# A change to a kernel

A Trainium2 kernel in Tile. Each change is traced through the code before it is run; then its result is given, and at the end why.

## The kernel

This version passes the check below. Parts that the changes do not touch are left out, as marked.

~~~python
from contextlib import ExitStack
import numpy as np
import concourse.bass as bass
import concourse.tile as tile
from concourse import mybir
from concourse._compat import with_exitstack
F32 = mybir.dt.float32
F32R = mybir.dt.float32r
BF16 = mybir.dt.bfloat16
U8 = mybir.dt.uint8
AF = mybir.ActivationFunctionType
ALU = mybir.AluOpType
AX = mybir.AxisListType
P = 128
B, S, D = 16, 64, 2048
T = B * S
NC = D // P
CTX = 1601
K_TOP = 38
# ... lines 20 to 22 left out
E, R = 8, 16
HALF = T // 2
HB = B // 2
CK = 4
REST = CTX - S
CUT = 53
# ... lines 29 to 34 stand in the diff
BIG = float(np.finfo(np.float32).max)
GONE = float(np.finfo(np.float32).min)
PAD = -3.0e38
C_ID, C_COS, C_SIN, C_MASK, C_ONE, C_SHIFT = 0, 128, 192, 256, 320, 321
N_SHIFT = 390
N_CONST = C_SHIFT + N_SHIFT
# ... lines 41 to 71 left out
def block_kernel(ctx: ExitStack, tc: tile.TileContext, xT, cT, cst, cw, gamma, beta,
# ... lines 73 to 75 left out
    const = ctx.enter_context(tc.tile_pool(name="const", bufs=1))
    big = ctx.enter_context(tc.tile_pool(name="big", bufs=1))
    psj = ctx.enter_context(tc.tile_pool(name="psj", bufs=4, space=PSUM))
    psa = ctx.enter_context(tc.tile_pool(name="psa", bufs=4, space=PSUM))
    dram = ctx.enter_context(tc.tile_pool(name="dram", bufs=1, space=bass.MemoryType.DRAM))
    def bank(name):
        return psa.tile([P, 512], F32, tag="psa", name=name)
    def jbank(name):
        return psj.tile([P, 512], F32, tag="psj", name=name)
    mean_w = const.tile([P, P], F32, name="mean_w")
    nc.vector.memset(mean_w, 1.0 / D)
    eps = const.tile([P, 1], F32, name="eps")
# ... lines 88 to 92 left out
    std0 = const.tile([P, T], F32, name="std0")
    rstds = const.tile([P, 2, HALF], F32, name="rstds")
    gate = const.tile([P, 2, NC, B], F32, name="gate")
    y_d = [dram.tile([NC, P, HALF], F32, name=f"y_d{h}") for h in range(2)]
    def crucial_any(ap, X, pooled):
        for b in range(B):
            h, b8 = divmod(b, HB)
            sel = ap.tile([P, NC, 72], F32, tag="sel", name=f"any_sel_{b}")
            for k in range(NC):
# ... lines 102 to 105 left out
                for r in range(4):
                    nc.vector.max(out=m8[:, r, :], in_=c)
                    nc.vector.match_replace(
                        out=c, in_to_replace=m8[:, r, :], in_values=c, imm_value=GONE)
                last = ap.tile([P, 72], F32, tag="last", name=f"any_last_{b}_{k}")
                nc.scalar.copy(last[:, :S], c[:, :S])
                nc.vector.max(out=last[:, S:], in_=c)
                nc.vector.match_replace(
                    out=sel[:, k, :], in_to_replace=last[:, S:], in_values=last, imm_value=GONE)
            mk = ap.tile([P, NC, S], U8, tag="mk", name=f"any_mk_{b}", bufs=1)
            nc.vector.tensor_scalar(mk, sel[:, :, :S], GONE, None, ALU.is_equal)
            nc.scalar.dma_start(out=m_rows(b), in_=mk)
            f = ap.tile([P, NC, S], F32, tag="f", name=f"any_f_{b}", bufs=1)
            for _ in pool_features(f, mk, X[h][:, :, b8 * S:(b8 + 1) * S], pooled[:, :, :, :, b]):
                pass
    def pool_features(f, mk, x, out):
        nc.vector.tensor_tensor(f, mk, x, ALU.mult)
        yield
        for side in range(2):
            for what, op in enumerate((ALU.max, ALU.add)):
# ... lines 126 to 132 stand in the diff
        quarter = cp.tile([P, P], BF16, name="quarter")
# ... lines 134 to 140 stand in the diff
            pm = bank(f"pm0_{h}")
            for k in range(NC):
                nc.tensor.matmul(pm, mean_w, X[h][:, k, :], start=(k == 0), stop=(k == NC - 1))
            nc.scalar.copy(mean0[:, cols], pm)
            yield
            pv = bank(f"pv0_{h}")
# ... lines 147 to 153 stand in the diff
            nc.scalar.activation(std0[:, cols], pv, AF.Sqrt, bias=eps)
            nc.vector.reciprocal(rstds[:, h, :], std0[:, cols])
            yield
            for k in range(NC):
                eng = nc.gpsimd if k % 2 else nc.vector
                eng.tensor_tensor(X[h][:, k, :], X[h][:, k, :], rstds[:, h, :], ALU.mult)
                yield
        def negated(dst, p, tmp, eng):
            eng.tensor_scalar(tmp, p, 0.0, 1.0 - BELOW, ALU.is_lt, ALU.mult)
            eng.tensor_scalar(tmp, tmp, -1.0, None, ALU.add)
# ... lines 164 to 177 stand in the diff
        def signs(out, c, bias, n=REST):
            nc.scalar.activation(junk[:, :n], c, AF.Sign, bias=bias, scale=BELOW, accum_out=out)
        def counts(out, cs, ps, nm):
            n = len(cs)
            y = cp.tile([P, 2, REST + 3], BF16, tag="cmp", name=f"cmp_{nm}", bufs=2)
            for i in range(n):
                nc.vector.tensor_scalar(y[:, i, :REST], cs[i], ps[i], None, ALU.is_gt)
            pc = bank(f"pc_{nm}")[:, :n * CUT].rearrange("p (i c) -> p i c", i=n)
            for j in range(REST // CUT):
# ... lines 187 to 198 stand in the diff
            d = small(g, f"d{nm}")
            nc.gpsimd.tensor_scalar(c, count, limit, None, ALU.is_le)
            nc.gpsimd.tensor_scalar(d, count, limit, None, ALU.is_gt)
            ca, db = small(g, f"ca{nm}", 2, n), small(g, f"db{nm}", 2, n)
            cb, db_ = (v.unsqueeze(2).unsqueeze(3).to_broadcast([P, G, 2, n]) for v in (c, d))
# ... lines 204 to 206 left out
            return ca
        def round1(g):
            b, k = divmod(g * G, NC)
# ... lines 210 to 224 stand in the diff
        def on_act(g):
            return g % (NC // G) != NC // G - 1
        def round3(g):
            b, k = divmod(g * G, NC)
            q = group.pop(g)
            cs, n3 = q["chosen"], batch[b]["n3"]
# ... lines 231 to 238 stand in the diff
            v = [cp.tile(shape[:2], F32, tag=f"pv{i}_{shape[1]}", name=f"pv{i}_{nm}", bufs=1)
                 for i in range(3)]
            eq, pr = (cp.tile(shape, F32, tag=f"pick{i}_{shape[1]}", name=f"pick{i}_{nm}", bufs=1)
                      for i in range(2))
            nc.vector.tensor_tensor(eq, icst[:, I_1:I_1 + n].unsqueeze(1).to_broadcast(shape),
                                    m.unsqueeze(2).to_broadcast(shape), ALU.is_equal)
            nc.vector.tensor_tensor(pr, eq, top, ALU.mult)
            nc.vector.tensor_reduce(v[0], pr, AX.X, ALU.add)
            nc.vector.tensor_scalar(v[2], m, 0.0, BIG, ALU.is_equal, ALU.mult)
            nc.vector.tensor_tensor(v[0], v[0], v[2], ALU.add)
            nc.vector.tensor_tensor(pr[:, :, 1:], eq[:, :, :n - 1], top[:, :, 1:], ALU.mult)
            nc.vector.tensor_reduce(v[1], pr[:, :, 1:], AX.X, ALU.add)
            return v[0], v[1]
        def end_batch(b):
            q = batch.pop(b)
            s1, s2, n3 = q["s1"], q["s2"], q["n3"]
            h, b8 = divmod(b, HB)
# ... lines 256 to 265 left out
            th, nxt = picked(m, q["top"][:, :, 0, :], 8, f"{b}")
# ... lines 267 to 271 left out
            yield
            mk = cp.tile([P, NC, S], U8, tag="mk", name=f"mk_{b}", bufs=2)
            nc.vector.tensor_tensor(mk, q["cand"], th.unsqueeze(2).to_broadcast([P, NC, S]),
                                    ALU.is_ge)
            nc.scalar.dma_start(out=m_rows(b), in_=mk)
            yield
            f = cp.tile([P, NC, S], F32, tag="f", name=f"f_{b}", bufs=1)
            yield from pool_features(f, mk, X[h][:, :, b8 * S:(b8 + 1) * S],
                                     pooled[:, :, :, :, b])
        def rest_of(b0, b1, J):
            nb = b1 - b0
            n, h = nb * NC, b0 // HB
            cols = slice(b0 * NC, b1 * NC)
            def t(shape, nm, dt=F32):
                return cp.tile(shape, dt, tag=f"r_{nm}", name=f"r_{nm}_{b0}", bufs=1)
            e8 = t([P, 8], "e8")
            nc.vector.max(out=e8, in_=enc[:, cols])
# ... lines 289 to 295 stand in the diff
                e = e8[:, j:j + 1]
                nc.vector.tensor_scalar(rowf[:, j, 0:1], e, -1.0, 0.0, ALU.add, ALU.max)
                nc.vector.tensor_scalar(rowf[:, j, 0:1], rowf[:, j, 0:1], float(P),
                                        icst[:, I_P:I_P + 1], ALU.mult, ALU.add)
            nc.vector.tensor_copy(row[:, :, 0], rowf[:, :, 0])
# ... lines 301 to 307 stand in the diff
            for j in range(J):
                ej = eq[:, j].rearrange("p b k -> p (b k)")
                nc.vector.tensor_scalar(ej, ids[:, cols], e8[:, j:j + 1], None, ALU.is_equal)
                nc.vector.tensor_tensor(tmp, ej, icst[:, I_ROW + b0 * NC:I_ROW + b1 * NC],
                                        ALU.mult)
                nc.vector.tensor_reduce(rowf[:, j, 1:2], tmp, AX.X, ALU.add)
# ... lines 314 to 316 left out
            eb = t([P, J, nb], "eb")
            nc.vector.tensor_reduce(eb, eq, AX.X, ALU.add)
            yield
            mine = t([P, nb, S], "wide")
            st = t([P, J, 2, S], "st")
            tc_ = slice(b0 * S, b1 * S)
            for j in range(J):
                for i, src in enumerate((mean0[:, tc_], rstds.rearrange("p h t -> p (h t)")[:, tc_])):
                    nc.vector.tensor_tensor(
                        mine, src.rearrange("p (b s) -> p b s", s=S),
                        eb[:, j].unsqueeze(2).to_broadcast([P, nb, S]), ALU.mult)
                    nc.vector.tensor_reduce(st[:, j, i], mine.rearrange("p b s -> p s b"), AX.X,
                                            ALU.add)
                yield
            nc.vector.tensor_tensor(xr, xr, st[:, :, 0], ALU.subtract)
            nc.vector.tensor_tensor(xr, xr, st[:, :, 1], ALU.mult)
# ... lines 333 to 341 stand in the diff
            na, nv = t([P, J], "na"), t([P, J], "nv")
            nc.vector.memset(w, 0.0)
            opts = top[:, :, :, :15]
            cut = S + ON_ACT
            for step in (8, 4, 2, 1):
                yield
# ... lines 348 to 355 stand in the diff
                nc.vector.tensor_scalar(cond, nv, K_TOP - step - ON_ACT / 2, None, ALU.is_le)
                nc.vector.scalar_tensor_tensor(w, cond, float(step), w, ALU.mult, ALU.add)
                if step > 1:
                    r = step - 1
                    nxt, alt = t([P, J, 2, r], f"opt{step}"), t([P, J, 2, r], f"alt{step}")
                    cb = cond.unsqueeze(2).unsqueeze(3).to_broadcast([P, J, 2, r])
                    nc.vector.tensor_tensor(nxt, opts[:, :, :, step:], cb, ALU.mult)
                    nc.vector.tensor_scalar(cond, cond, 0.0, None, ALU.is_equal)
                    nc.vector.tensor_tensor(alt, opts[:, :, :, :r], cb, ALU.mult)
                    nc.vector.tensor_tensor(nxt, nxt, alt, ALU.add)
# ... lines 366 to 374 stand in the diff
            yield
            f, vals = t([P, J, S], "f"), t([P, 2, 2, J], "vals")
            for _ in pool_features(f, mk, xr, vals):
                pass
            part = pooled[:, :, :, :, b0:b1].rearrange("p a s k b -> p (a s) b k")
            here = t([P, 4, nb, NC], "wide")
            for j in range(J):
                yield
                v4 = vals[:, :, :, j].rearrange("p a s -> p (a s)")
                nc.vector.tensor_tensor(
                    here.rearrange("p a b k -> p a (b k)"),
                    eq[:, j].rearrange("p b k -> p (b k)").unsqueeze(1).to_broadcast([P, 4, n]),
                    v4.unsqueeze(2).to_broadcast([P, 4, n]), ALU.mult)
                nc.vector.tensor_scalar(eq[:, j], eq[:, j], 0.0, None, ALU.is_equal)
                for a in range(4):
                    nc.vector.tensor_tensor(part[:, a], part[:, a], eq[:, j], ALU.mult)
                    nc.vector.tensor_tensor(part[:, a], part[:, a], here[:, a], ALU.add)
# ... lines 392 to 394 left out
            nc.vector.tensor_reduce(some, eb, AX.X, ALU.add)
            nc.vector.tensor_tensor(bad, bad, some, ALU.mult)
            for j in range(J):
                nc.vector.tensor_tensor(over, over, bad[:, j:j + 1], ALU.max)
        groups, per = B * NC // G, NC // G
        aside = []
        norms = {}
        def advance(gen, steps=1):
            for _ in range(steps):
                if next(gen, True) is True:
                    return True
            return False
        def pooling():
            for b in range(B):
                while b not in ended or norms[b // HB] is not None:
                    yield
                yield from end_batch(b)
# ... lines 412 to 448 stand in the diff
                if advance(gen):
                    aside.remove(gen)
    X = [big.tile([P, NC, HALF], F32, tag=f"half{h}", name=f"X{h}") for h in range(2)]
    m_d = dram.tile([B * P * NC + P, S], U8, name="m_d")
    def m_rows(b):
        return m_d[b * P * NC:(b + 1) * P * NC, :].rearrange("(p k) c -> p k c", k=NC)
    with tc.tile_pool(name="gate", bufs=1) as gp:
# ... lines 456 to 530 stand in the diff
    def split(hi, lo, src):
        nc.scalar.copy(hi, src)
        nc.vector.tensor_tensor(lo, src, hi.bitcast(F32), ALU.subtract)
    def weights(src, nm):
        raw = wp.tile([P, 512], F32, tag="raw", name=f"w_{nm}", bufs=4)
        nc.sync.dma_start(out=raw, in_=src)
        hi = wp.tile([P, 512], F32R, tag="hi", name=f"wh_{nm}")
        lo = wp.tile([P, 512], F32R, tag="lo", name=f"wl_{nm}")
        split(hi, lo, raw)
# ... lines 540 to 544 left out
    def operand(h, nm):
        return tuple(spool.tile([P, NC, HALF], F32R, tag=f"s{i}", name=f"s{i}_{nm}{h}")
                     for i in range(2))
    def project(wsrc, xs, nm, last=True):
        out = jbank(f"pp_{nm}")
        for c in range(NC // CK):
            hi, lo = weights(wsrc[:, c * 512:(c + 1) * 512], f"{nm}_{c}")
            for i in range(CK):
                k = c * CK + i
                cols = slice(i * P, (i + 1) * P)
# ... lines 555 to 603 stand in the diff
        nc.vector.tensor_tensor(t, mean, mean, ALU.mult)
        nc.vector.tensor_tensor(t, pv, t, ALU.subtract)
# ... lines 606 to 617 stand in the diff
    def split_heads(Q, xs):
        for k in range(NC):
            src = grouped(Q)[:, k // REPS, k % REPS // 2, :, k % 2, :]
            split(*(v[:, k, :].rearrange("p (b s) -> p b s", s=S) for v in xs), src)
    cosb, sinb = (csb[:, c:c + S].unsqueeze(1).to_broadcast([P, HB, S]) for c in (C_COS, C_SIN))
    maskb = csb[:, C_MASK:C_MASK + S].unsqueeze(1).to_broadcast([P, HB, S])
    def rotated(dst, p, nm):
        sw = tp.tile([P, HALF], F32, tag="ta", name=f"sw_{nm}")
        for i in range(4):
            j = i ^ 1
            nc.scalar.copy(sw[32 * i:32 * i + 32, :], p[32 * j:32 * j + 32, :])
        t = tp.tile([P, HALF], F32, tag="tb", name=f"t_{nm}")
        t, p, sw = (v.rearrange("p (b s) -> p b s", s=S) for v in (t, p, sw))
# ... lines 631 to 644 stand in the diff
                    w = weights(wk[k], f"k{h}_{k}")
                    for m in range(4):
                        cols = slice(m * P, (m + 1) * P)
                        product(pk[m], [v[:, cols] for v in w], x, first, last)
                if pv:
                    w = weights(wv[k], f"v{h}_{k}")
# ... lines 651 to 661 stand in the diff
            "p (k y b r s) -> p k y b r s", k=KP, y=2, b=HB, r=2)
    def queries(h, xs, kp, Q):
        for r in range(REPS):
            p = project(wq[kp * REPS + r], xs, f"q{h}_{kp}_{r}")
            rotated(grouped(Q)[:, kp, r // 2, :, r % 2, :], p, f"q{h}_{kp}_{r}")
    def attention(h, kp, Q, V, KT):
        pt = tp.tile([P, 2, 4, 2, P], F32, tag="pt", name=f"pt{h}_{kp}", bufs=1)
        for e in range(2):
            er = slice(64 * e, 64 * e + 64)
            for y in range(2):
                nm = f"{h}_{kp}_{e}_{y}"
                psc = bank(f"psc_{nm}").rearrange("p (b s) -> p b s", s=S)
                for b in range(HB):
                    tok = slice(b * S, (b + 1) * S)
                    nc.tensor.matmul(
                        psc[:, b, :], grouped(Q)[er, kp, y, b].rearrange("p r s -> p (r s)"),
                        KT[er, kp, tok], start=True, stop=True)
                sc = tp.tile([P, HB, S], F32, tag="sc", name=f"sc_{nm}")
                nc.vector.tensor_tensor(sc, psc, maskb, ALU.add)
                mx = tp.tile([P, HB], F32, tag="mx", name=f"mx_{nm}")
                nc.vector.tensor_reduce(mx, sc, AX.X, ALU.max)
                nc.vector.tensor_tensor(
                    sc, sc, mx.unsqueeze(2).to_broadcast([P, HB, S]), ALU.subtract)
                nc.scalar.activation(sc, sc, AF.Exp, scale=1.0 / 8)
                sm = tp.tile([P, HB], F32, tag="sm", name=f"sm_{nm}")
                nc.vector.tensor_reduce(sm, sc, AX.X, ALU.add)
                nc.vector.reciprocal(sm, sm)
                nc.gpsimd.tensor_tensor(
                    sc, sc, sm.unsqueeze(2).to_broadcast([P, HB, S]), ALU.mult)
                ppt = bank(f"ppt_{nm}").rearrange("p (b n) -> p b n", n=P)
                for i in range(4):
                    nc.tensor.transpose(
                        ppt[:, i, :], sc[:, 2 * i:2 * i + 2, :].rearrange("p b s -> p (b s)"),
                        ident)
                nc.scalar.copy(pt[:, e, :, y, :], ppt)
        for i2 in range(0, 4, 2):
            for b2 in range(2):
                br = slice(64 * b2, 64 * b2 + 64)
                po = bank(f"po{h}_{kp}_{i2}_{b2}").rearrange("p (i n) -> p i n", i=2)
                for e in range(2):
                    kv = 2 * kp + e
                    for i in range(2):
                        nc.tensor.matmul(po[64 * e:64 * e + 64, i, :],
                                         V[br, i2 + i, kv * HD:(kv + 1) * HD],
                                         pt[br, e, i2 + i, :, :], start=True, stop=True)
                for y in range(2):
                    dst = grouped(Q)[:, kp, y, 2 * i2 + b2:2 * i2 + b2 + 3:2]
                    nc.scalar.copy(dst.rearrange("p b r s -> p b (r s)"),
                                   po[:, :, y * P:(y + 1) * P])
    def oproj(h, xs, m, X2):
        yl = tp.tile([P, HALF], F32, tag="ta", name=f"yl{h}_{m}")
# ... lines 713 to 715 left out
    def norm3(h, X2):
        cols = slice(h * HALF, (h + 1) * HALF)
        mean, rstd = std0[:, cols], rstds[:, h, :]
        acc = tp.tile([P, HALF], F32, tag="acc0", name=f"acc3_{h}", bufs=1)
# ... lines 720 to 724 left out
        pm = bank(f"pm3_{h}")
        nc.tensor.matmul(pm, mean_w, acc, start=True, stop=True)
        nc.scalar.copy(mean, pm)
        nc.vector.tensor_tensor(mean0[:, cols], mean0[:, cols], mean, ALU.add)
        acc = tp.tile([P, HALF], F32, tag="acc1", name=f"acc4_{h}", bufs=1)
        for k in range(NC):
# ... lines 731 to 734 left out
            else:
                sq = tp.tile([P, HALF], F32, tag="tb", name=f"sq3_{h}_{k}")
                nc.scalar.activation(sq, x, AF.Square)
                nc.vector.tensor_tensor(acc, acc, sq, ALU.add)
        pv = bank(f"pv3_{h}")
        nc.tensor.matmul(pv, mean_w, acc, start=True, stop=True)
        nc.scalar.activation(rstd, pv, AF.Sqrt, bias=eps)
# ... lines 742 to 744 left out
            t = tp.tile([P, HALF], F32, tag="tb", name=f"xn_{h}_{k}")
# ... lines 746 to 752 left out
    def experts(h, xs):
        NT = HALF // P
        pg = bank(f"pg{h}")
        for k in range(NC):
            cols = slice(k * E, (k + 1) * E)
            product(pg[:E, :], [g[:, cols] for g in GW[:2]], (xs[0][:, k, :], xs[1][:, k, :]),
                    k == 0, k == NC - 1)
        lgT = tp.tile([P, HALF], F32, tag="ta", name=f"lgT{h}")
# ... lines 761 to 764 left out
        lg = tp.tile([P, NT, E + 6], F32, name=f"lg{h}", tag="lg", bufs=1)
# ... lines 766 to 768 left out
        two = tp.tile([P, NT, 8], F32, name=f"two{h}", tag="two", bufs=1)
# ... lines 770 to 774 left out
        for t in range(NT):
            nc.vector.match_replace(out=sel[:, t, :], in_to_replace=two[:, t, :],
                                    in_values=lg[:, t, :], imm_value=GONE)
# ... lines 778 to 786 left out
        wx = tp.tile([P, NT, E, R], F32, name=f"wx{h}", tag="ta")
# ... lines 788 to 794 left out
        low = tp.tile([P, HALF], F32, tag="tb", name=f"low{h}")
# ... lines 796 to 798 left out
        both = tp.tile([P, 2, HALF], F32R, tag="pt", name=f"parts{h}", bufs=1)
        parts = both[:, 0, :], both[:, 1, :]
        split(*parts, low)
        return parts
    def ffn(h, xs, X2, low):
        cols = slice(h * HALF, (h + 1) * HALF)
        for m in range(NC):
            if m % 4 == 0:
                w = weights(lb[:, m * P:(m + 4) * P], f"lb{h}_{m}")
            p = project(bw[m], xs, f"b{h}_{m}", last=False)
            lc = slice(m % 4 * P, (m % 4 + 1) * P)
            product(p, [v[:, lc] for v in w], low, False, True)
            res = tp.tile([P, HALF], F32, tag="ta", name=f"res_{h}_{m}")
            nc.vector.scalar_tensor_tensor(
                res, p, BB[:, m:m + 1], X2[:, m, :], ALU.add, ALU.add)
            nc.vector.tensor_tensor(res, res, mean0[:, cols], ALU.add)
# ... lines 815 to 828 stand in the diff
        attention(0, kp, Q0, V, KT)
    xs = operand(1, "x")
    split_half(X[1], xs)
    Q1 = new_half(1, "Q")
    for kp in range(KP):
        queries(1, xs, kp, Q1)
    V, KT = keys_values(1, xs, False)
    xs = operand(0, "o")
    split_heads(Q0, xs)
# ... lines 838 to 845 stand in the diff
    X2[1] = new_half(1, "X2_")
    for m in range(NC):
        oproj(1, xs, m, X2[1])
    xs = operand(0, "f")
# ... lines 850 to 853 left out
    xs = operand(1, "f")
# ... lines 855 to 857 left out
def blocks(w):
    k, m = w.shape
# ... lines 860 to 863 left out
def kernel(x, ctx_4096, L0_xattn_conv_w, L0_xattn_bn_gamma, L0_xattn_bn_beta, L0_attn_wq,
# ... lines 865 to 869 left out
    ins = {
# ... lines 871 to 878 left out
        "xr": a(x).transpose(0, 2, 1).reshape(B * D, S),
# ... lines 880 to 892 left out
    for name, v in ins.items():
        arrays[f"in_{name}_dram"] = v = np.ascontiguousarray(v)
# ... lines 895 to 901 stand in the diff
~~~

## The check

Each version is built for the chip and then run in the instruction-level simulator with its race detector on. The run must end, and the outputs must be finite and agree with the reference within bounds. A version can fail by a data race, a semaphore race, a deadlock, NaN or inf, wrong values, a read of memory that it has not written, or a refusal by the build. The simulator fills memory that was never written with NaN and refuses most reads of bytes that still belong to an earlier tile. Tile gives a tile its slot at its first write; tiles of one tag take their slots in the order in which the code first writes them, while other ready work may be reordered; a deadlock over slots is found when the kernel is built.

## Change 1, to the kernel above

~~~diff
--- before.py
+++ after.py
@@ -29,6 +29,7 @@
 G = 2
 AHEAD = 2
 SEARCHED = (0, 8, 2), (8, 15, 2), (15, 16, 1)
+HURRY = 500
 ON_ACT = 740
 BELOW = 1.0 - 2.0 ** -24
 EPS = 1e-5
@@ -126,7 +127,10 @@
                 nc.vector.tensor_reduce(out[:, what, side], f, AX.X, op)
                 yield
             if side == 0:
-                nc.gpsimd.tensor_tensor(f, x, f, ALU.subtract)
+                for i in range(0, f.shape[1], 4):
+                    part = slice(i, min(i + 4, f.shape[1]))
+                    nc.gpsimd.tensor_tensor(f[:, part], x[:, part], f[:, part], ALU.subtract)
+                    yield
     def crucial(cp, X, pooled, over):
         icst = cp.tile([P, N_IDX], F32, name="icst")
         nc.scalar.dma_start(out=icst, in_=idx)
@@ -134,7 +138,7 @@
         nc.vector.tensor_scalar(quarter, ident, 0.25, None, ALU.mult)
         enc = cp.tile([P, B * NC], F32, name="enc")
         ids = icst[:, I_KB:I_KB + B * NC]
-        junk = cp.tile([P, REST], BF16, name="junk")
+        junk = cp.tile([P, REST], mybir.dt.int8, name="junk")
         batch, group = {}, {}
         def ln1(h):
             cols = slice(h * HALF, (h + 1) * HALF)
@@ -147,7 +151,7 @@
             for k in range(NC):
                 eng = nc.gpsimd if k % 2 else nc.vector
                 eng.tensor_tensor(X[h][:, k, :], X[h][:, k, :], mean0[:, cols], ALU.subtract)
-                sq = cp.tile([P, HALF], F32, tag="sq", name=f"sq0_{h}_{k}", bufs=1)
+                sq = cp.tile([P, HALF], F32, tag="f", name=f"sq0_{h}_{k}", bufs=1)
                 nc.scalar.activation(sq, X[h][:, k, :], AF.Square)
                 nc.tensor.matmul(pv, mean_w, sq, start=(k == 0), stop=(k == NC - 1))
                 yield
@@ -164,14 +168,14 @@
             eng.tensor_tensor(dst, p, tmp, ALU.mult)
         def start_batch(b):
             q = batch[b] = {}
-            c = q["cand"] = cp.tile([P, NC, S], F32, tag="cand", name=f"cand{b}", bufs=3)
+            c = q["cand"] = cp.tile([P, NC, S], F32, tag="cand", name=f"cand{b}", bufs=2)
             nc.scalar.dma_start(out=c, in_=cc[b].rearrange("p (k c) -> p k c", k=NC))
             top = q["top"] = cp.tile([P, NC, 2, 8], F32, tag="top", name=f"top_{b}", bufs=4)
             for nm in ("s1", "s2", "n3"):
                 q[nm] = cp.tile([P, NC], F32, tag=nm, name=f"{nm}_{b}", bufs=4)
             for k in range(NC):
                 nc.vector.max(out=top[:, k, 0, :], in_=c[:, k, :])
-                if k % 4 == 3:
+                if k % 8 == 7:
                     yield
             t = cp.tile([P, NC, 8], F32, tag="neg", name=f"neg_{b}", bufs=1)
             negated(top[:, :, 1, :], top[:, :, 0, :], t, nc.gpsimd)
@@ -187,12 +191,14 @@
                 nc.tensor.matmul(pc, quarter, y[:, :n, j * CUT:(j + 1) * CUT],
                                  start=(j == 0), stop=(j == REST // CUT - 1))
             nc.vector.tensor_reduce(out, pc, AX.X, ALU.add)
+        def column_tile(nm):
+            return cp.tile([P, CTX], F32, tag="ctx", name=nm, bufs=11)
         def load(g):
             b, k = divmod(g * G, NC)
-            c = cp.tile([P, G, CTX], F32, tag="ctx", name=f"ctx{g}", bufs=5)[:, :, :REST]
+            cs = [column_tile(f"ctx{g}_{i}")[:, :REST] for i in range(G)]
             for i in range(G):
-                nc.sync.dma_start(out=c[:, i, :], in_=cT[b, (k + i) * P:(k + i + 1) * P, S:])
-            group[g] = {"c": c}
+                nc.sync.dma_start(out=cs[i], in_=cT[b, (k + i) * P:(k + i + 1) * P, S:])
+            group[g] = {"c": cs}
         def small(g, nm, *shape):
             return cp.tile([P, G, *shape], F32, tag=nm, name=f"{nm}_{g}", bufs=3)
         def choose(g, nm, n, c, count, limit, a, b):
@@ -210,15 +216,14 @@
             q, top, ks = group[g], batch[b]["top"], slice(k, k + G)
             sg = small(g, "sg")
             for i in range(G):
-                signs(sg[:, i:i + 1], q["c"][:, i, :], top[:, k + i, 1, 3:4])
+                signs(sg[:, i:i + 1], q["c"][i], top[:, k + i, 1, 3:4])
             q["chosen"] = choose(g, "1", 3, batch[b]["s1"][:, ks], sg, 2.0 * 34 - REST,
                                  top[:, ks, :, 4:7], top[:, ks, :, 0:3])
         def round2(g):
             b, k = divmod(g * G, NC)
             q, cs, ks = group[g], group[g]["chosen"], slice(k, k + G)
             n2 = small(g, "n2")
-            counts(n2, [q["c"][:, i, :] for i in range(G)],
-                   [cs[:, i, 0, 1:2] for i in range(G)], f"2_{g}")
+            counts(n2, q["c"], [cs[:, i, 0, 1:2] for i in range(G)], f"2_{g}")
             nc.gpsimd.tensor_tensor(n2, n2, batch[b]["s1"][:, ks], ALU.add)
             q["chosen"] = choose(g, "2", 1, batch[b]["s2"][:, ks], n2, 36 / 4,
                                  cs[:, :, :, 2:3], cs[:, :, :, 0:1])
@@ -231,8 +236,8 @@
             a = 0
             if on_act(g):
                 a = 1
-                signs(n3[:, k:k + 1], q["c"][:, 0, :], cs[:, 0, 1, :])
-            counts(n3[:, k + a:k + G], [q["c"][:, i, :] for i in range(a, G)],
+                signs(n3[:, k:k + 1], q["c"][0], cs[:, 0, 1, :])
+            counts(n3[:, k + a:k + G], q["c"][a:],
                    [cs[:, i, 0, :] for i in range(a, G)], f"3_{g}")
         def picked(m, top, n, nm):
             shape = list(top.shape)
@@ -289,7 +294,7 @@
             nc.vector.tensor_tensor(over, over, e8[:, J:J + 1], ALU.max)
             eq = t([P, J, nb, NC], "eq")
             row, rowf = t([P, J, 2], "row", mybir.dt.int32), t([P, J, 2], "rowf")
-            c = cp.tile([P, J, CTX], F32, tag="ctx", name=f"r_c_{b0}", bufs=5)
+            c = [column_tile(f"r_c_{b0}_{j}") for j in range(J)]
             xr = t([P, J, S], "xr")
             tmp = t([P, n], "tmp")
             for j in range(J):
@@ -301,7 +306,7 @@
             for j in range(J):
                 at = bass.IndirectOffsetOnAxis(ap=row[:, j, 0:1], axis=0)
                 nc.gpsimd.indirect_dma_start(
-                    out=c[:, j, :], out_offset=None,
+                    out=c[j], out_offset=None,
                     in_=cT.rearrange("b l c -> (b l) c"), in_offset=at)
                 nc.gpsimd.indirect_dma_start(out=xr[:, j, :], out_offset=None, in_=xr_d,
                                              in_offset=at)
@@ -333,9 +338,9 @@
             top = t([P, J, 2, 16], "top")
             left = t([P, S], "left")
             for j in range(J):
-                nc.vector.max(out=top[:, j, 0, :8], in_=c[:, j, :S])
+                nc.vector.max(out=top[:, j, 0, :8], in_=c[j][:, :S])
                 nc.vector.match_replace(out=left, in_to_replace=top[:, j, 0, :8],
-                                        in_values=c[:, j, :S], imm_value=GONE)
+                                        in_values=c[j][:, :S], imm_value=GONE)
                 nc.vector.max(out=top[:, j, 0, 8:], in_=left)
             negated(top[:, :, 1, :], top[:, :, 0, :], t([P, J, 16], "neg"), nc.vector)
             w, cond = t([P, J], "w"), t([P, J], "cond")
@@ -348,8 +353,8 @@
                 p = opts[:, :, :, step - 1:step]
                 for j in range(J):
                     y = cp.tile([P, REST], BF16, tag="cmp", name=f"r_y_{b0}_{step}_{j}", bufs=2)
-                    signs(na[:, j:j + 1], c[:, j, S:cut], p[:, j, 1, :], ON_ACT)
-                    nc.vector.tensor_scalar(y[:, :CTX - cut], c[:, j, cut:], p[:, j, 0, :], None,
+                    signs(na[:, j:j + 1], c[j][:, S:cut], p[:, j, 1, :], ON_ACT)
+                    nc.vector.tensor_scalar(y[:, :CTX - cut], c[j][:, cut:], p[:, j, 0, :], None,
                                             ALU.is_gt, op1=ALU.add, accum_out=nv[:, j:j + 1])
                 nc.vector.scalar_tensor_tensor(nv, na, 0.5, nv, ALU.mult, ALU.add)
                 nc.vector.tensor_tensor(nv, nv, w, ALU.add)
@@ -366,9 +371,8 @@
                     opts = nxt
             th, nx = picked(w, top[:, :, 0, :], 16, f"r{b0}")
             mk = t([P, J, S], "mk", U8)
-            nc.vector.tensor_tensor(mk, c[:, :, :S], th.unsqueeze(2).to_broadcast([P, J, S]),
-                                    ALU.is_ge)
             for j in range(J):
+                nc.vector.tensor_scalar(mk[:, j], c[j][:, :S], th[:, j:j + 1], None, ALU.is_ge)
                 nc.gpsimd.indirect_dma_start(
                     out=m_d, out_offset=bass.IndirectOffsetOnAxis(ap=row[:, j, 1:2], axis=0),
                     in_=mk[:, j, :], in_offset=None)
@@ -412,37 +416,42 @@
                 for unit in SEARCHED:
                     if unit[1] == b + 1:
                         aside.append(rest_of(*unit))
+        def load_x(h, k):
+            nc.scalar.dma_start(out=X[h][:, k, :], in_=xT[k * P:(k + 1) * P,
+                                                          h * HALF:(h + 1) * HALF])
         ended = set()
         norms = {h: ln1(h) for h in range(2)}
         aside.append(pooling())
         for _ in start_batch(0):
             pass
+        for k in range(NC):
+            load_x(0, k)
         starting = None
         for g in range(-AHEAD, groups + 2):
             if g + AHEAD < groups:
                 load(g + AHEAD)
-            for h, first in ((0, -AHEAD), (1, 24)):
-                if first <= g < first + 8:
-                    for k in (2 * (g - first), 2 * (g - first) + 1):
-                        nc.scalar.dma_start(out=X[h][:, k, :], in_=xT[
-                            k * P:(k + 1) * P, h * HALF:(h + 1) * HALF])
-            if 0 <= g - 2 < groups:
-                round3(g - 2)
-                if (g - 2) % per == per - 1:
-                    ended.add((g - 2) // per)
-            if 0 <= g - 1 < groups:
-                round2(g - 1)
+            if 24 <= g < 32:
+                for k in (2 * (g - 24), 2 * (g - 24) + 1):
+                    load_x(1, k)
+            with tc.high_priority(offset=HURRY):
+                if 0 <= g < groups:
+                    round1(g)
+                if 0 <= g - 1 < groups:
+                    round2(g - 1)
+                if 0 <= g - 2 < groups:
+                    round3(g - 2)
+            if 0 <= g - 2 < groups and (g - 2) % per == per - 1:
+                ended.add((g - 2) // per)
             if 0 <= g < groups:
-                round1(g)
-                if g % per == 2 and g // per + 1 < B:
+                if g % per == 4 and g // per + 1 < B:
                     starting = start_batch(g // per + 1)
                 if starting and advance(starting):
                     starting = None
-            for h, first, pace in ((0, 6, 3), (1, 36, 1)):
+            for h, first, pace in ((0, -1, 10), (1, 36, 1)):
                 if g >= first and norms[h] and advance(norms[h], pace):
                     norms[h] = None
             for gen in list(aside):
-                if advance(gen):
+                if advance(gen, 2):
                     aside.remove(gen)
         while aside:
             for gen in list(aside):
@@ -456,75 +465,88 @@
         pooled = gp.tile([P, 2, 2, NC, B], F32, name="pooled")
         over = gp.tile([P, 1], F32, name="over")
         nc.vector.memset(over, 0.0)
+        band = gp.tile([P, 2, 3 * P], F32, name="band")
+        gab = gp.tile([P, 2], F32, name="gab")
+        nc.scalar.dma_start(out=gab[:, 0:1], in_=gamma.partition_broadcast(P))
+        nc.scalar.dma_start(out=gab[:, 1:2], in_=beta.partition_broadcast(P))
+        part = gp.tile([P, 2], F32, name="part")
+        stat = gp.tile([P, 2, 2], F32, name="stat")
+        rs = gp.tile([P, 2], F32, name="rs")
+        with tc.tile_pool(name="bands", bufs=1) as bp:
+            band_c = bp.tile([P, N_SHIFT], F32, name="band_c")
+            nc.scalar.dma_start(out=band_c, in_=cst[:, C_SHIFT:C_SHIFT + N_SHIFT])
+            wsb = bp.tile([P, 14], F32, name="wsb")
+            nc.scalar.dma_start(out=wsb, in_=cw.partition_broadcast(P))
+            for ch in range(2):
+                for t in range(7):
+                    shift = band_c[:, t:t + 3 * P]
+                    w = wsb[:, ch * 7 + t:ch * 7 + t + 1]
+                    if t == 0:
+                        nc.vector.tensor_scalar(band[:, ch, :], shift, w, None, ALU.mult)
+                    else:
+                        nc.vector.scalar_tensor_tensor(
+                            band[:, ch, :], shift, w, band[:, ch, :], ALU.mult, ALU.add)
+        def gates():
+            for side, n in ((0, K_TOP), (1, S - K_TOP)):
+                v = pooled[:, 1, side, :, :]
+                nc.vector.tensor_scalar(v, v, 1.0 / S, S / n, ALU.mult, ALU.mult)
+            pz = bank("pz")
+            pz4 = pz.rearrange("p (s k b) -> p s k b", s=2, k=NC)
+            for ch in range(2):
+                nc.tensor.matmul(pz4, band[:, ch, P:2 * P], pooled[:, ch, :, :, :],
+                                 start=(ch == 0), stop=False)
+            for ch in range(2):
+                nc.tensor.matmul(pz4[:, :, :NC - 1, :], band[:, ch, :P], pooled[:, ch, :, 1:, :],
+                                 start=False, stop=False)
+                nc.tensor.matmul(pz4[:, :, 1:, :], band[:, ch, 2 * P:],
+                                 pooled[:, ch, :, :NC - 1, :], start=False, stop=(ch == 1))
+            g2 = gate.rearrange("p s k b -> p s (k b)")
+            nc.vector.tensor_copy(g2, pz.rearrange("p (s n) -> p s n", s=2))
+            for what in range(2):
+                if what == 0:
+                    nc.vector.tensor_reduce(part, g2, AX.X, ALU.add)
+                else:
+                    sq = pooled[:, 0].rearrange("p s k b -> p s (k b)")
+                    for side in range(2):
+                        nc.vector.tensor_scalar(
+                            g2[:, side, :], g2[:, side, :], stat[:, 0, side:side + 1], None,
+                            ALU.subtract)
+                    nc.vector.tensor_tensor(sq, g2, g2, ALU.mult)
+                    nc.vector.tensor_reduce(part, sq, AX.X, ALU.add)
+                pst = bank(f"pst_{what}")
+                nc.tensor.matmul(pst[:, :2], mean_w, part, start=True, stop=True)
+                nc.vector.tensor_scalar(stat[:, what, :], pst[:, :2], 1.0 / 16, None, ALU.mult)
+            nc.scalar.activation(rs, stat[:, 1, :], AF.Sqrt, bias=eps)
+            nc.vector.reciprocal(rs, rs)
+            for side in range(2):
+                g = g2[:, side, :]
+                nc.vector.tensor_scalar(g, g, rs[:, side:side + 1], gab[:, 0:1],
+                                        ALU.mult, ALU.mult)
+                nc.vector.tensor_scalar(g, g, gab[:, 1:2], 0.0, ALU.add, ALU.max)
+            nc.scalar.activation(g2, g2, AF.Sigmoid)
+            nc.vector.tensor_tensor(gate[:, 0], gate[:, 0], gate[:, 1], ALU.subtract)
+        def load_masks():
+            for h in range(2):
+                n = HB * P * NC
+                nc.sync.dma_start(
+                    out=M[:, h * HB:(h + 1) * HB].rearrange("p b k c -> p b (k c)"),
+                    in_=m_d[h * n:(h + 1) * n, :].rearrange("(b p k) c -> p b (k c)", p=P, k=NC))
         with tc.tile_pool(name="count", bufs=1) as cp:
             crucial(cp, X, pooled, over)
+        kvp = ctx.enter_context(tc.tile_pool(name="kvp", bufs=1, side="right"))
+        M = kvp.tile([P, B, NC, S], U8, tag="kv", name="M")
         pany = bank("pany")
         nc.tensor.matmul(pany[:1, :1], over, csb[:, C_ONE:C_ONE + 1], start=True, stop=True)
         some = gp.tile([1, 1], mybir.dt.int32, name="some")
         nc.vector.tensor_copy(some, pany[:1, :1])
+        load_masks()
+        gates()
         again = nc.values_load(some, min_val=0, max_val=P)
         with tc.If(again > 0):
             with tc.tile_pool(name="again", bufs=2) as ap:
                 crucial_any(ap, X, pooled)
-        for side, n in ((0, K_TOP), (1, S - K_TOP)):
-            v = pooled[:, 1, side, :, :]
-            nc.vector.tensor_scalar(v, v, 1.0 / S, S / n, ALU.mult, ALU.mult)
-        band_c = gp.tile([P, N_SHIFT], F32, name="band_c")
-        nc.scalar.dma_start(out=band_c, in_=cst[:, C_SHIFT:C_SHIFT + N_SHIFT])
-        wsb = gp.tile([P, 14], F32, name="wsb")
-        nc.scalar.dma_start(out=wsb, in_=cw.partition_broadcast(P))
-        gsb = gp.tile([P, 1], F32, name="gsb")
-        nc.scalar.dma_start(out=gsb, in_=gamma.partition_broadcast(P))
-        bsb = gp.tile([P, 1], F32, name="bsb")
-        nc.scalar.dma_start(out=bsb, in_=beta.partition_broadcast(P))
-        band = gp.tile([P, 2, 3 * P], F32, name="band")
-        for ch in range(2):
-            for t in range(7):
-                shift = band_c[:, t:t + 3 * P]
-                w = wsb[:, ch * 7 + t:ch * 7 + t + 1]
-                if t == 0:
-                    nc.vector.tensor_scalar(band[:, ch, :], shift, w, None, ALU.mult)
-                else:
-                    nc.vector.scalar_tensor_tensor(
-                        band[:, ch, :], shift, w, band[:, ch, :], ALU.mult, ALU.add)
-        pz = bank("pz")
-        pz4 = pz.rearrange("p (s k b) -> p s k b", s=2, k=NC)
-        for ch in range(2):
-            nc.tensor.matmul(pz4, band[:, ch, P:2 * P], pooled[:, ch, :, :, :],
-                             start=(ch == 0), stop=False)
-        for ch in range(2):
-            nc.tensor.matmul(pz4[:, :, :NC - 1, :], band[:, ch, :P], pooled[:, ch, :, 1:, :],
-                             start=False, stop=False)
-            nc.tensor.matmul(pz4[:, :, 1:, :], band[:, ch, 2 * P:], pooled[:, ch, :, :NC - 1, :],
-                             start=False, stop=(ch == 1))
-        g2 = gate.rearrange("p s k b -> p s (k b)")
-        nc.vector.tensor_copy(g2, pz.rearrange("p (s n) -> p s n", s=2))
-        part = gp.tile([P, 2], F32, name="part")
-        stat = gp.tile([P, 2, 2], F32, name="stat")
-        for what in range(2):
-            if what == 0:
-                nc.vector.tensor_reduce(part, g2, AX.X, ALU.add)
-            else:
-                sq = pooled[:, 0].rearrange("p s k b -> p s (k b)")
-                for side in range(2):
-                    nc.vector.tensor_scalar(
-                        g2[:, side, :], g2[:, side, :], stat[:, 0, side:side + 1], None,
-                        ALU.subtract)
-                nc.vector.tensor_tensor(sq, g2, g2, ALU.mult)
-                nc.vector.tensor_reduce(part, sq, AX.X, ALU.add)
-            pst = bank(f"pst_{what}")
-            nc.tensor.matmul(pst[:, :2], mean_w, part, start=True, stop=True)
-            nc.vector.tensor_scalar(stat[:, what, :], pst[:, :2], 1.0 / 16, None, ALU.mult)
-        rs = gp.tile([P, 2], F32, name="rs")
-        nc.scalar.activation(rs, stat[:, 1, :], AF.Sqrt, bias=eps)
-        nc.vector.reciprocal(rs, rs)
-        for side in range(2):
-            g = g2[:, side, :]
-            nc.vector.tensor_scalar(g, g, rs[:, side:side + 1], gsb, ALU.mult, ALU.mult)
-            nc.vector.tensor_scalar(g, g, bsb, 0.0, ALU.add, ALU.max)
-        nc.scalar.activation(g2, g2, AF.Sigmoid)
-    nc.vector.tensor_tensor(gate[:, 0], gate[:, 0], gate[:, 1], ALU.subtract)
-    kvp = ctx.enter_context(tc.tile_pool(name="kvp", bufs=1))
+            load_masks()
+            gates()
     spool = ctx.enter_context(tc.tile_pool(name="spool", bufs=1))
     wp = ctx.enter_context(tc.tile_pool(name="wp", bufs=3))
     tp = ctx.enter_context(tc.tile_pool(name="tp", bufs=2))
@@ -555,49 +577,33 @@
                 product(out, (hi[:, cols], lo[:, cols]), (xs[0][:, k, :], xs[1][:, k, :]),
                         k == 0, last and k == NC - 1)
         return out
-    M = kvp.tile([P, B, NC, S], U8, tag="kv", name="M")
-    for h in range(2):
-        n = HB * P * NC
-        nc.sync.dma_start(out=M[:, h * HB:(h + 1) * HB].rearrange("p b k c -> p b (k c)"),
-                          in_=m_d[h * n:(h + 1) * n, :].rearrange("(b p k) c -> p b (k c)",
-                                                                  p=P, k=NC))
-    def mixed(h):
+    def mixed(h, k, sums):
         cols = slice(h * HALF, (h + 1) * HALF)
+        u = tp.tile([P, HALF], F32, tag="ta", name=f"u_{h}_{k}")
+        for b in range(HB):
+            bc = slice(b * S, (b + 1) * S)
+            g1, g0 = (gate[:, s, k, h * HB + b:h * HB + b + 1] for s in range(2))
+            mk = M[:, h * HB + b, k, :]
+            if b < 4:
+                nc.scalar.activation(u[:, bc], mk, AF.Identity, bias=g0, scale=g1)
+            else:
+                nc.vector.tensor_scalar(u[:, bc], mk, g1, g0, ALU.mult, ALU.add)
+        nc.vector.tensor_tensor(u, u, std0[:, cols], ALU.add)
+        x = X[h][:, k, :]
+        nc.vector.tensor_tensor(x, x, u, ALU.mult)
+        sq = tp.tile([P, HALF], F32, tag="tb", name=f"sq1_{h}_{k}")
+        nc.scalar.activation(sq, x, AF.Square)
         if h == 0:
-            pm, pv = bank(f"pm1_{h}"), bank(f"pv1_{h}")
-        acc = [tp.tile([P, HALF], F32, tag=f"acc{i}", name=f"acc{i}_{h}", bufs=1) for i in range(2)] if h else None
-        for k in range(NC):
-            u = tp.tile([P, HALF], F32, tag="ta", name=f"u_{h}_{k}")
-            for b in range(HB):
-                bc = slice(b * S, (b + 1) * S)
-                g1, g0 = (gate[:, s, k, h * HB + b:h * HB + b + 1] for s in range(2))
-                if b < 4:
-                    nc.scalar.activation(u[:, bc], M[:, h * HB + b, k, :], AF.Identity, bias=g0, scale=g1)
+            nc.tensor.matmul(sums[0], mean_w, x, start=(k == 0), stop=(k == NC - 1))
+            nc.tensor.matmul(sums[1], mean_w, sq, start=(k == 0), stop=(k == NC - 1))
+        else:
+            for i, v in enumerate((x, sq)):
+                if k == 0:
+                    nc.gpsimd.tensor_copy(sums[i], v)
                 else:
-                    nc.vector.tensor_scalar(u[:, bc], M[:, h * HB + b, k, :], g1, g0, ALU.mult, ALU.add)
-            nc.vector.tensor_tensor(u, u, std0[:, cols], ALU.add)
-            x = X[h][:, k, :]
-            nc.vector.tensor_tensor(x, x, u, ALU.mult)
-            sq = tp.tile([P, HALF], F32, tag="tb", name=f"sq1_{h}_{k}")
-            nc.scalar.activation(sq, x, AF.Square)
-            if h == 0:
-                nc.tensor.matmul(pm, mean_w, x, start=(k == 0), stop=(k == NC - 1))
-                nc.tensor.matmul(pv, mean_w, sq, start=(k == 0), stop=(k == NC - 1))
-            elif k == 0:
-                nc.gpsimd.tensor_copy(acc[0], x)
-                nc.gpsimd.tensor_copy(acc[1], sq)
-            else:
-                nc.gpsimd.tensor_tensor(acc[0], acc[0], x, ALU.add)
-                nc.vector.tensor_tensor(acc[1], acc[1], sq, ALU.add)
-        return (pm, pv) if h == 0 else acc
-    def moments(h, sums):
+                    nc.gpsimd.tensor_tensor(sums[i], sums[i], v, ALU.add)
+    def moments(h, pm, pv):
         cols = slice(h * HALF, (h + 1) * HALF)
-        if h:
-            pm, pv = bank(f"pm1_{h}"), bank(f"pv1_{h}")
-            nc.tensor.matmul(pm, mean_w, sums[0], start=True, stop=True)
-            nc.tensor.matmul(pv, mean_w, sums[1], start=True, stop=True)
-        else:
-            pm, pv = sums
         mean, rstd = std0[:, cols], rstds[:, h, :]
         nc.scalar.copy(mean, pm)
         t = tp.tile([P, HALF], F32, tag="ta", name=f"m2_{h}")
@@ -606,12 +612,13 @@
         nc.scalar.activation(t, t, AF.Sqrt, bias=eps)
         nc.vector.reciprocal(rstd, t)
         nc.vector.tensor_tensor(mean0[:, cols], mean0[:, cols], mean, ALU.add)
-    def normed(h):
-        for k in range(NC):
-            x = X[h][:, k, :]
-            nc.vector.tensor_tensor(x, x, std0[:, h * HALF:(h + 1) * HALF], ALU.subtract)
-            nc.scalar.dma_start(out=y_d[h][k], in_=x)
-            nc.vector.tensor_tensor(x, x, rstds[:, h, :], ALU.mult)
+    def normed(h, k, xs=None):
+        x = X[h][:, k, :]
+        nc.vector.tensor_tensor(x, x, std0[:, h * HALF:(h + 1) * HALF], ALU.subtract)
+        nc.scalar.dma_start(out=y_d[h][k], in_=x)
+        nc.vector.tensor_tensor(x, x, rstds[:, h, :], ALU.mult)
+        if xs:
+            split(xs[0][:, k, :], xs[1][:, k, :], x)
     def split_half(src, xs):
         for k in range(NC):
             split(xs[0][:, k, :], xs[1][:, k, :], src[:, k, :])
@@ -631,14 +638,16 @@
         nc.vector.tensor_tensor(t, p, cosb, ALU.mult)
         nc.gpsimd.tensor_tensor(sw, sw, sinb, ALU.mult)
         nc.vector.tensor_tensor(dst, t, sw, ALU.add)
-    def keys_values(h, xs, both):
-        KV = kvp.tile([P, 2, 4, HALF], F32, tag="kv", name=f"KV{h}")
-        V, KT = KV[:, 0], KV[:, 1]
-        steps = [(0, 1)] if both else [(0,), (1,)]
+    def keys_values(h, xs, both, before=None):
+        steps = [(0, 1)] if both else [(1,), (0,)]
+        KV = None
         for step in steps:
-            pk = [jbank(f"pk{h}_{m}") for m in range(4)] if 1 in step else None
-            pv = [(bank if both else jbank)(f"pv{h}_{m}") for m in range(4)] if 0 in step else None
+            pk = ([(bank if both else jbank)(f"pk{h}_{m}") for m in range(4)]
+                  if 1 in step else None)
+            pv = [jbank(f"pv{h}_{m}") for m in range(4)] if 0 in step else None
             for k in range(NC):
+                if before:
+                    before(k)
                 x = xs[0][:, k, :], xs[1][:, k, :]
                 first, last = k == 0, k == NC - 1
                 if pk:
@@ -651,11 +660,15 @@
                     for m in range(4):
                         cols = slice(m * P, (m + 1) * P)
                         product(pv[m], [v[:, cols] for v in x], w, first, last)
+            if KV is None:
+                KV = kvp.tile([P, 2, 4, HALF], F32, tag="kv", name=f"KV{h}")
+                V, KT = KV[:, 0], KV[:, 1]
+            for m in range(4):
+                if pv:
+                    (nc.vector.tensor_copy if m % 2 else nc.scalar.copy)(V[:, m, :], pv[m])
             for m in range(4):
                 if pk:
                     rotated(KT[:, m, :].rearrange("p (b s) -> p b s", s=S), pk[m], f"k{h}_{m}")
-                if pv:
-                    nc.scalar.copy(V[:, m, :], pv[m])
         return V, KT
     def grouped(Q):
         return Q.rearrange("p k t -> p (k t)").rearrange(
@@ -815,14 +828,24 @@
             nc.scalar.dma_start(out=outT[m * P:(m + 1) * P, cols], in_=res)
     def new_half(h, nm):
         return big.tile([P, NC, HALF], F32, tag=f"half{h}", name=f"{nm}{h}")
-    moments(0, mixed(0))
-    normed(0)
+    sums = bank("pm1_0"), bank("pv1_0")
+    for k in range(NC):
+        mixed(0, k, sums)
+    moments(0, *sums)
     xs = operand(0, "x")
-    split_half(X[0], xs)
-    sums = mixed(1)
-    V, KT = keys_values(0, xs, True)
-    moments(1, sums)
-    normed(1)
+    sums = [tp.tile([P, HALF], F32, tag=f"acc{i}", name=f"acc{i}", bufs=1) for i in range(2)]
+    def before(k):
+        normed(0, k, xs)
+        if k:
+            mixed(1, k - 1, sums)
+    V, KT = keys_values(0, xs, True, before)
+    mixed(1, NC - 1, sums)
+    pm, pv = bank("pm1_1"), bank("pv1_1")
+    nc.tensor.matmul(pm, mean_w, sums[0], start=True, stop=True)
+    nc.tensor.matmul(pv, mean_w, sums[1], start=True, stop=True)
+    moments(1, pm, pv)
+    for k in range(NC):
+        normed(1, k)
     Q0 = new_half(0, "Q")
     for kp in range(KP):
         queries(0, xs, kp, Q0)
@@ -838,8 +861,8 @@
     X2 = [new_half(0, "X2_"), None]
     for m in range(NC):
         oproj(0, xs, m, X2[0])
-        if m % 4 == 3:
-            attention(1, m // 4, Q1, V, KT)
+        if m % 3 == 0 and m < 12:
+            attention(1, m // 3, Q1, V, KT)
     norm3(0, X2[0])
     xs = operand(1, "o")
     split_heads(Q1, xs)
@@ -895,7 +918,7 @@
         args.append(nc.dram_tensor(f"in_{name}_dram", v.shape, mybir.dt.from_np(v.dtype),
                                    kind="ExternalInput").ap())
     args.append(nc.dram_tensor("out_0_dram", (D, T), F32, kind="ExternalOutput").ap())
-    with tile.TileContext(nc) as tc:
+    with tile.TileContext(nc, schedule_with_timeline_sim=True) as tc:
         block_kernel(tc, *args)
     r = run_bass_kernel_spmd(nc, [arrays], core_ids=[0])
     return np.ascontiguousarray(r.results[0]["out_0_dram"].T).reshape(B, S, D)
~~~

### Trace

1. Hunks in order.
   - Constants: `HURRY = 500`.
   - `pool_features`: the Pool subtract is cut into parts of 4 with yields.
   - `crucial`: `junk` becomes int8; `sq0` moves to tag `f`; `cand` goes 3→2 bufs; `start_batch` yields less often.
   - Tag `ctx`: 5 pair tiles become 11 single tiles, with `c[:, i, :]` becoming `c[i]` throughout.
   - `rest_of`: same `ctx` change; the `mk` compare runs per j.
   - Main loop: X half 0 is loaded up front, rounds go 1,2,3 under `high_priority`, paces change.
   - Gate: `band` is built early, `gates()` and `load_masks()` run before the `If` and again inside it, and `kvp` opens on the right with M (tag `kv`).
   - `mixed` and `normed` work per k; `moments` now takes `pm` and `pv`.
   - `keys_values`: the `before` hook, `pk` in psa, `pv` in psj, and `KV` (tag `kv`) created after the k loop.
   - Driver: `mixed(1, k-1)` and `normed(0, k)` run inside the hook; `attention(1, ...)` is called at m = 0,3,6,9; the scheduler gets a flag.

2. `pool_features`. With `f.shape[1]` = 16 the parts are 0:4, 4:8, 8:12, 12:16. In `rest_of`, J = 2 or 1 gives one part, 0:2 or 0:1. Together they cover what the one subtract covered, and Pool touches only SBUF. Closed.

3. `junk` as int8. Sign gives -1, 0 or 1, all exact in int8. The Trainium skill (ScalarE activation tables) says the accumulator output sums the fp32 results, so `sg` does not lose width. Closed.

4. Tag `f`, bufs=1, shared by `f_{b}` and `sq0_1_k`. `ln1(1)` begins at g=36 while `pool_features` of a batch below 8 may be between yields. `sq0_1_k` then waits for `f_{b}` to be released. Do the remaining readers of `f_{b}` need `sq0`? They are reductions and subtracts on X[0] and `pooled`. Neither needs `pv0_1` or a bank, so no cycle.

5. `cand`, 2 bufs. Batch b is ended at g = 8b+9, and its compare against `cand` follows within a few pooling steps. `cand{b+2}` is written at g = 8(b+1)+4 = 8b+12. Even if it comes earlier than the reader, that reader does not need batch b+2. `start_batch` runs at g%8 = 4 and 5 for the maxima, leaving 6 and 7 for its tail. The old schedule spent 2..5 on the maxima and left the same two. Closed.

6. `ctx`, 11 slots. At `load(g+2)`, groups g-2..g+1 hold 8 and a live `rest_of` holds 2. The first new tile makes 11 and the second waits for `round3(g-2)`. That round may follow `round1(g)` through `junk`, and of the `ctx` tiles `round1(g)` reads only those of `load(g)`. No cycle. Each tile is 1601*4 = 6404 bytes, so the tag grows by 6404. `cand` gives back 4096, `sq` 2048 and `junk` 1537. The total cannot be formed because several sizes are left out.

7. `rest_of` overlap on its bufs=1 tags. Unit (15,16) starts only after `end_batch(15)`. Pooling of batch 15 begins at g=129, and the tail advances each generator one step at a time. The longer `pool_features` (four more yields) gives unit (8,15) more lead than before. No new inversion of `wide` against `eq` shows in the printed lines.

8. `gates()` twice. It scales `pooled[:, 1]` in place and squares into `pooled[:, 0]`. Does the second call use spoiled data? Inside the `If`, `crucial_any` rewrites `pooled[:, :, :, :, b]` for every b before it, and `g2` is rewritten from `pz`. `load_masks()` after it reloads M. Values close. `part`, `stat`, `rs`, `gab` and `band` all live in gp and are written before use.

9. M in `kvp`: 16*16*64 = 16384 bytes as U8. KV: 2*4*512*4 = 16384 bytes. Both use tag `kv` in a pool with bufs=1, so one slot. KV can get it only when every reader of M has finished.

10. Readers of M are in `mixed`: `mk = M[:, h * HB + b, k, :]`. The driver runs `mixed(0, 0..15)`, then `keys_values(0, xs, True, before)`. The hook reads:
    `normed(0, k, xs)`
    `if k: mixed(1, k - 1, sums)`
    k=0 calls none; k=1 calls `mixed(1, 0)`; k=8 calls `mixed(1, 7)`; k=15 calls `mixed(1, 14)`. The last, `mixed(1, NC - 1, sums)`, stands after `keys_values` returns.

11. KV's first write is inside `keys_values`, after the k loop: `(nc.vector.tensor_copy if m % 2 else nc.scalar.copy)(V[:, m, :], pv[m])`. So KV's first write comes before M's last read in code order, and the copy must wait for `mixed(1, 15)`. Is that only a reordering? It would be if `mixed(1, 15)` could run without anything blocked behind KV. Its needs are M, X[1], `gate`, `std0`, `sums`, a `ta` tile `u_1_15` and a `tb` tile.

12. Tag `ta` in `tp`, bufs=2. In `keys_values`, `rotated` runs for m = 0..3 and each takes `sw = tp.tile(..., tag="ta")` and `t` with `tb`. Code order on `ta`: `u_1_14`, `sw_k0_0`, `sw_k0_1`, `sw_k0_2`, `sw_k0_3`, `u_1_15`.
    - `sw_k0_0` is filled by `nc.scalar.copy` from `pk[0]` and multiplied by `sinb`. Its last reader is `nc.vector.tensor_tensor(dst, t, sw, ALU.add)` with `dst` in KT, which is KV.
    - `sw_k0_1` takes the second slot and ends with the same kind of add.
    - `sw_k0_2` needs `sw_k0_0` or `sw_k0_1` released, so it needs an add into KV.
    - `u_1_15` comes after `sw_k0_2` and `sw_k0_3` in its tag.

13. The ring is: add into KT waits for slot `kv` → `kv` waits for M's last read in `mixed(1, 15)` → that read writes `u_1_15` and waits for a `ta` slot → `ta` waits for `sw_k0_0` and its successors → they wait for the add into KT. Can reordering break it? First writes within one tag keep code order, so `u_1_15` cannot overtake `sw_k0_2`. Does `tb` help? It closes the same ring: `t_k0_0` and `t_k0_1` also end in the add into KT. Is the slot perhaps free for another reason, such as the side="right" pool holding more? It has bufs=1 and only tag `kv`. The ring closes on every schedule.

14. PSUM around it. `pk` takes 4 psa banks after `pm1_0` and `pv1_0` are released by `moments(0, ...)`; `pv` takes 4 psj banks. `mixed(1, ...)` uses no bank, so PSUM adds no cycle. In the old code KV also followed M's readers, because all of `mixed(1)` preceded `keys_values`. That protection is gone for k=15.

15. Remaining places. `attention(1, m // 3)` gives kp 0,1,2,3 at m = 0,3,6,9, all four. Its condition `m % 3 == 0 and m < 12` excludes 12 and 15. With `both` false the steps are now (1,) then (0,), KV is created after the first step, and its previous holder KV0 is last read in `attention(0, ...)`, ahead in code. Closed.

16. Weighing. The slot ring over `kv` and `ta` holds on every schedule and would be met while the kernel is built. Smaller doubts, such as the SBUF total, the repeated tile names in the second `gates()` and the int8 type, are only possible. Forecast: a deadlock over slots found by the build.

Verdict before the run: it deadlocks (chance of passing: 4 in 100).

### Result

The version deadlocked.

~~~text
DeadlockException: Deadlock detected!
Tile lg1_28117 (needed by I-28118, InstMemset from kernel.py::779) is waiting for a slot of tag 'lg' of pool 'tp' (bufs=1); all of that tag's slots are held by lg0_26490.
Tile two1_28121 (needed by I-28122, InstMemset from kernel.py::783) is waiting for a slot of tag 'two' of pool 'tp' (bufs=1); all of that tag's slots are held by two0_26494.
Tile KV0_19346 (needed by I-19347, InstTensorCopy from kernel.py::668) is waiting for a slot of tag 'kv' of pool 'kvp' (bufs=1); all of that tag's slots are held by M_13780.
Tile sw_k0_2_19369 (needed by I-19370, InstTensorCopy from kernel.py::635) is waiting for a slot of tag 'ta' of pool 'tp' (bufs=2); all of that tag's slots are held by sw_k0_0_19351, sw_k0_1_19360.
Tile pp_q0_0_0_19462 (needed by I-19469, InstMatmult from kernel.py::564) is waiting for a slot of tag 'psj' of pool 'psj' (bufs=4); all of that tag's slots are held by pv0_0_18461, pv0_1_18462, pv0_2_18463, pv0_3_18464.
Tile wh_q0_0_0_3_19519 (needed by I-19521, InstTensorCopy from kernel.py::554) is waiting for a slot of tag 'hi' of pool 'wp' (bufs=3); all of that tag's slots are held by wh_q0_0_0_0_19465, wh_q0_0_0_1_19483, wh_q0_0_0_2_19501.
Tile w_q0_0_1_3_19599 (needed by I-19600, InstDMACopy from kernel.py::558) is waiting for a slot of tag 'raw' of pool 'wp' (bufs=4); all of that tag's slots are held by w_q0_0_0_3_19517, w_q0_0_1_0_19545, w_q0_0_1_1_19563, w_q0_0_1_2_19581.
If the tiles on a line above must be live at the same time, raise bufs= for their tag or give some of them another tag.
  line 921, in kernel: with tile.TileContext(nc, schedule_with_timeline_sim=True) as tc:
~~~

## Trying a fix

Steps 10 to 13 found it: KV0 waits for M's slot of `kv`, and sw_k0_2 waits behind sw_k0_0 and sw_k0_1 in `ta`, ahead of u_1_15. The repair must place `mixed(1, 15)` before KV0's first write; the hook's last call does so and keeps the interleaving.

~~~diff
--- before.py
+++ after.py
@@ -839,6 +839,7 @@
         if k:
             mixed(1, k - 1, sums)
+        if k == NC - 1:
+            mixed(1, k, sums)
     V, KT = keys_values(0, xs, True, before)
-    mixed(1, NC - 1, sums)
     pm, pv = bank("pm1_1"), bank("pv1_1")
     nc.tensor.matmul(pm, mean_w, sums[0], start=True, stop=True)
~~~

Every reader of M now precedes KV0's first write, and `u_1_15` takes its `ta` slot before `sw_k0_0`, so neither tag can hold the other back. The sums still run from k = 0 to 15 once each, with no new tile or bank. What remains is a fault the deadlock may have hidden: the second `gates()` inside the `If`. Passing is likelier than not. Chance of passing: 84 in 100.

The patched version passed the check.

The run confirms that the ring was the only fault the check met; the patched version was not run on a chip. The patch cures the fault, gives up no part of the change, and no other such place shows in the printed lines. "The repair must place" is too strong: another tag for `u` would also break the ring, though that was not run. "Neither tag can hold the other back" is false: `sw_k0_2` still waits on the add into KV0, and so on slot `kv`; only the way back is gone.

## Why change 1 failed

The deciding rule, that tiles of one tag are first written in code order, is given with the check; the tags and bufs come from the code. It keeps the last read of M behind the scratch tiles of `rotated`, whatever else is reordered. The earlier kernel was safe because the whole of `mixed(1)` stood before `keys_values`.

On a chip. The build stops while the instructions are being ordered, so no program exists and nothing reaches a chip.

The trace in hindsight. The forecast was right, and by the real cause; steps 10 to 12 and the `ta` ring of step 13 decided it. The ring that step 13 draws through `tb` is none of its own, apart from `ta`: M's last reads write `u_1_15`, a `ta` tile, and the `tb` tile `sq1_1_15` is first written only after them, so M's release does not wait for the slot of `sq1_1_15`.

Steps 6 and 7 rest partly on left-out lines: the total space was not formed, and the claim of no new inversion covers printed lines only. The patched version keeps the right-side pool, the int8 `junk`, the second `gates()` and the 11 `ctx` slots, so those doubts are settled as far as this check goes.

To carry over. When work is pipelined across a call that first writes a tile of a tag whose slots are all held, check whether any iteration still reads the old tile after that write in code. Such a read alone does not deadlock. It does when the read needs a scratch tile whose tag is filled, earlier in code, by tiles that cannot be released before the new tile has its slot, and no other slot of the new tile's tag can come free, as here with bufs=1.
